# A change to a kernel

A Trainium2 kernel in raw Bass. Each change is traced through the code before it is run; then its result is given, and at the end why.

## The inputs

The reference program's inputs, by name, type and shape:

~~~text
x: float32 [1, 256, 512]
ctx_1024: float32 [1, 25088, 512]
L0_xattn_Wq: float32 [128, 512]
L0_xattn_bq: float32 [128]
L0_xattn_Wk: float32 [128, 512]
L0_xattn_bk: float32 [128]
L0_xattn_Wv: float32 [512, 512]
L0_xattn_bv: float32 [512]
L0_attn_W_kv_down: float32 [512, 128]
L0_attn_W_k_up: float32 [128, 512]
L0_attn_W_v_up: float32 [128, 512]
L0_attn_W_q: float32 [512, 512]
L0_attn_W_q_rope: float32 [512, 32]
L0_attn_W_k_rope: float32 [128, 32]
L0_attn_W_o: float32 [512, 512]
L0_ffn_gate_w: float32 [8, 512]
L0_ffn_wg: float32 [8, 512, 128]
L0_ffn_wu: float32 [8, 512, 128]
L0_ffn_wd: float32 [8, 128, 512]
~~~

## The kernel

This version passes the check below. Parts that the changes do not touch are left out, as marked.

~~~python
from contextlib import ExitStack
import concourse.bass as bass
from concourse import mybir
ALU = mybir.AluOpType
ACT = mybir.ActivationFunctionType
F32 = mybir.dt.float32
F32R = mybir.dt.float32r
BF16 = mybir.dt.bfloat16
U32 = mybir.dt.uint32
AX_X = mybir.AxisListType.X
P = 128
T = 256
D = 512
TILE = 2048
EPS = 1e-5
SC = 1.0 / float(P) ** 0.5
HALF = (slice(0, TILE // 2), slice(TILE // 2, TILE))
UNITS = [(0, list(range(8))), (1, list(range(4))), (0, list(range(8, 16)))] + \
    [(1, list(range(4 * k, 4 * k + 4))) for k in range(1, 4)]
NU = len(UNITS)
class Steps:
    def __init__(self, sem, names, inc=1):
        self.sem, self.names, self.inc, self.done = sem, list(names), inc, 0
        self.value = {n: inc * (i + 1) for i, n in enumerate(self.names)}
        assert len(self.value) == len(self.names)
    def of(self, name):
        return self.sem, self.value[name]
    def mark(self, name):
        assert self.names[self.done] == name, (self.names[self.done], name)
        self.done += 1
        return self.sem, self.inc
class Named:
    pass
def half(r):
    return slice(r * P, r * P + P)
def flat(t):
    return t.rearrange("p a b -> p (a b)")
def signals(nc, ctx, NB):
    def steps(name, names, inc=1):
        return Steps(ctx.enter_context(nc.semaphore("s_" + name)), names, inc)
    s = Named()
    tiles, last = range(NB), NB - 1
# ... lines 43 to 73 left out
    s.zh, s.zl, s.za = (steps(n, tiles) for n in ("zh", "zl", "za"))
    s.av, s.avh = (steps(n, range(NB - 2)) for n in ("av", "avh"))
    s.uph, s.upl = (steps(n, range(10)) for n in ("uph", "upl"))
    s.wqh, s.wql, s.woh, s.wol = (steps(n, range(2)) for n in ("wqh", "wql", "woh", "wol"))
    s.zs, s.zs1, s.zr = (steps(n, ["z"]) for n in ("zs", "zs1", "zr"))
    s.xb = steps("xb", range(2))
    s.av0, s.av1 = steps("av0", ["y"]), steps("av1", ["y"])
    s.ya = steps("ya", [0, (1, 0), (1, 1)])
    s.yt, s.yt_e, s.yt_l, s.xp = (steps(n, range(2)) for n in ("yt", "yt_e", "yt_l", "xp"))
    s.x1 = steps("x1", range(4))
    s.cs = steps("cs", range(2))
    s.hqh, s.hql, s.ck, s.ckv, s.qr, s.kr, s.k, s.v, s.ve = (
        steps(n, range(2)) for n in ("hqh", "hql", "ck", "ckv", "qr", "kr", "k", "v", "ve"))
    s.ka = steps("ka", [(0, 0), (0, 1), (0, 2), (0, 3), (1, 0), (1, 1), (1, 2), (1, 3)])
    s.rt = steps("rt", [(r, k) for r in range(2) for k in range(3)])
# ... lines 89 to 108 left out
def program(nc, x, ctxn, ctxt, wkt, wqt, wvt, bqk, bv, kvd, kup, vup, wq, qrope, krope, wo, gate, wg, wu, wd,
            cossin, ident, mask, iota, out):
    NB = ctxn.shape[0] // D
    last = NB - 1
    with ExitStack() as ctx:
        s = signals(nc, ctx, NB)
        def sb(name, shape, dt=F32):
            return ctx.enter_context(nc.sbuf_tensor(name, shape, dt))
        def several(name, n, shape, dt=F32):
            with ExitStack() as group:
                return [group.enter_context(nc.sbuf_tensor(f"{name}{i}", shape, dt)) for i in range(n)]
        def once(name, shape, dt=F32):
            with nc.sbuf_tensor(name, shape, dt) as t:
                return t
        ps = [ctx.enter_context(nc.psum_tensor(f"ps{i}", [P, 1024], F32)) for i in range(4)]
        def bank(i):
            return ps[i // 2][:, 512 * (i % 2):512 * (i % 2) + 512]
        bqk_s = sb("bqk_s", [P, 2])
        id_s = sb("id_s", [P, P])
        x_s = sb("x_s", [P, 2, D])
        h_s = sb("h_s", [P, 2, D])
        yTh = once("yTh", [P, 4, T], F32R)
# ... lines 131 to 133 left out
        yTl = once("yTl", [P, 4, T], F32R)
# ... lines 135 to 143 left out
        wvh = sb("wvh", [P, 4, D], F32R)
        aT, _ = several("aT", 2, [P, 4, T])
        aTl, aTh = several("aTs", 2, [P, 4, T], F32R)
        wvl = sb("wvl", [P, 4, D], F32R)
# ... lines 148 to 168 left out
        def sm(name, shape, dt=F32):
            return stream.enter_context(nc.sbuf_tensor(name, shape, dt))
# ... lines 171 to 177 left out
        wql = sm("wql", [P, 4, D], F32R)
# ... lines 179 to 190 left out
        wqh = once("wqh", [P, 4, D], F32R)
# ... lines 192 to 198 left out
        _, hqh, hql = several("hq", 3, [P, 4, T], F32R)
# ... lines 200 to 203 left out
        def sa(name, shape, dt=F32):
            return att.enter_context(nc.sbuf_tensor(name, shape, dt))
# ... lines 206 to 210 left out
        rt = rtx.enter_context(nc.sbuf_tensor("rt", [32, 3, 2, T], F32))
        cs2 = rtx.enter_context(nc.sbuf_tensor("cs2", [64, 2, T], F32))
# ... lines 213 to 223 left out
        x1, y_s = x_s, h_s
# ... lines 225 to 232 left out
        SB, TB = ((4, 6), (5, 7)), (0, 3)
        UB, IB = ((5, 7), (4, 0)), (3, 6)
        SIDES = ((2, slice(0, T)), (5, slice(T, D)))
        def stat(k, n=2):
            return st[:, k:k + n]
        def col(m, k, n=1):
            return st[:, 32 * (m % 2) + k:32 * (m % 2) + k + n]
        def raw_t(b):
            return raw1 if b == 1 else rawt
        def raw_n(b, k):
            return wst if (b, k) == (1, 1) else rawn[:, HALF[k]]
        def t_landed(b, k):
            return (s.dtb if b == 1 else s.dt)[k]
        def n_landed(b, k):
            return s.dn0 if k == 0 else s.dn1b if b == 1 else s.dn1
        def n_part(parts, spare, b, k):
            return spare[:, HALF[1]] if (b, k) == (last, 1) else parts[(2 * b + k) % 3][:]
        def up_turn(b):
            i = (b - 17) // 2
            return i if b >= 17 and b % 2 == 1 and i < len(ups) else None
        def chunks(bk):
            return bank(bk).rearrange("p (c n) -> p c n", c=4)
        def sbank(p, u):
            return bank(SB[p % 2][u])
        def weights_t(p, u):
            return (s.wta if (p, u) in s.wta.value else s.wtv).of((p, u))
        block = ctx.enter_context(nc.Block())
        @block.sync
        def _(e):
            def load_t(b, k):
                e.dma_start(raw_t(b)[:, HALF[k]], ctxt[b][:, HALF[k]]).then_inc(*t_landed(b, k).mark(b))
            def load_n(b, k):
                e.dma_start(raw_n(b, k), ctn[b][:, HALF[k]]).then_inc(*n_landed(b, k).mark(b))
            def t_split(b, k):
                e.wait_ge(*s.th.of((b, k)))
                e.wait_ge(*s.tl.of((b, k)))
            def n_split(b, k):
                e.wait_ge(*s.nh.of((b, k)))
                e.wait_ge(*s.nl.of((b, k)))
# ... lines 272 to 308 left out
                    e.dma_start(wq_s[:], wq).then_inc(*s.dwq2.mark("w"))
            n_split(last, 1)
            e.dma_start(wo_s[:], wo).then_inc(*s.dwo.mark("w"))
            wdp = [flat(wd[:, 2 * k:2 * k + 2, :]) for k in range(4)]
            e.wait_ge(*s.kp.of(last))
            e.dma_start(wds[0][:], wdp[0]).then_inc(*s.dwd[0].mark(0))
            e.wait_ge(*s.av1.of("y"))
            e.dma_start(wds[1][:], wdp[1]).then_inc(*s.dwd[1].mark(1))
            for k in range(2):
                e.wait_ge(*s.wdl.of(k))
                e.dma_start(wds[k][:], wdp[k + 2]).then_inc(*s.dwd[k].mark(k + 2))
            for i, (r, cols) in enumerate(((0, slice(0, D)), (1, SIDES[0][1]), (1, SIDES[1][1]))):
                e.wait_ge(*s.o.of(i))
                e.dma_start(outr[:, r, cols], o_s[:, r, cols]).then_inc(*s.dout.mark(i))
            e.wait_ge(*s.dout.of(2))
        @block.gpsimd
        def _(e):
            e.memset(wz[:], 0.0).then_inc(*s.wz.mark("wz"))
            e.memset(zacc[:], 0.0).then_inc(*s.pz.mark("zacc"))
            e.memset(one_s[:], 1.0).then_inc(*s.pz.mark("one"))
        @block.scalar
        def _(e):
            def copy(dst, src, scale=1.0):
                return e.activation(dst, src, ACT.Copy, scale=scale)
            def table(fn, c=1):
                return e.activation(sq[0:1, c:c + 1], sq[0:1, 0:1], fn)
            def split_t(b, k):
                e.wait_ge(*t_landed(b, k).of(b))
                if b == 1:
                    e.wait_ge(*s.kw.of(k))
                    e.wait_ge(*s.tl.of((0, k)))
                copy(th[:, HALF[k]], raw_t(b)[:, HALF[k]]).then_inc(*s.th.mark((b, k)))
            def split_n(b, k):
                e.wait_ge(*n_landed(b, k).of(b))
                if k == 0 and b >= 2:
                    e.wait_ge(*s.av.of(b - 2))
                if k == 1 and 1 <= b < last:
                    e.wait_ge(*s.avh.of(b - 1))
                copy(n_part(nh, th, b, k), raw_n(b, k)).then_inc(*s.nh.mark((b, k)))
            def key_part(b):
                e.wait_ge(*s.kp.of(b))
                e.activation(kph[:], bank(b % 2), ACT.Identity, bias=bqk_s[:, 1:2]).then_inc(*s.kph.mark(b))
            def weights(b):
                for g in range(2):
                    e.wait_ge(*s.s.of((b, g)))
                    if b and g == 0:
                        e.wait_ge(*s.zl.of(b - 1))
                        e.wait_ge(*s.za.of(b - 1))
                    gs = slice(512 * g, 512 * g + 512)
                    e.activation(zf[:, gs], bank(2 + g), ACT.Sigmoid, scale=SC).then_inc(*s.zf.mark((b, g)))
                e.wait_ge(*s.zf.of((b, 1)))
                copy(zh[b % 2][:], zf[:]).then_inc(*s.zh.mark(b))
            def query_weights(k):
                if k == 0:
                    e.wait_ge(*s.dwq2.of("w"))
                e.wait_ge(*s.th.of((last, k)))
                e.wait_ge(*s.tl.of((last, k)))
                n = slice(2 * k, 2 * k + 2)
                copy(flat(wqh[:, n]), flat(wq_s[:, n]), -0.125).then_inc(*s.wqh.mark(k))
            e.dma_start(wk_s[:], wkt).then_inc(*s.dwk.mark("w"))
            e.dma_start(id_s[:], ident).then_inc(*s.did.mark("w"))
            e.dma_start(bqk_s[:], bqk).then_inc(*s.dbk.mark("w"))
            e.wait_ge(*s.sq0.of("sq"))
# ... lines 372 to 380 left out
            e.wait_ge(*s.lnt.of(("first", 0)))
            copy(hT[:, :, 0:P], chunks(6), 2.0).then_inc(*s.lne_a.mark("first"))
            split_n(0, 0)
            split_t(1, 0)
# ... lines 385 to 402 left out
                    query_weights(0)
                i = up_turn(b)
                if i is not None:
                    e.wait_ge(*s.dup.of(i))
                    copy(ups[i][1], wst).then_inc(*s.uph.mark(i))
            weights(last)
            def sum_turned(r, bk):
                e.wait_ge(*s.yt.of(r))
                copy(yTh[:, :, half(r)], chunks(bk)).then_inc(*s.yt_e.mark(r))
            def output_weights(k):
                n = slice(2 * k, 2 * k + 2)
                copy(flat(woh[:, n]), flat(wo_s[:, n])).then_inc(*s.woh.mark(k))
            def root(m):
                e.wait_ge(*s.ln.of(("aggr", m)))
                e.activation(col(m, 14), col(m, 9), ACT.Sqrt, bias=eps_s[:]).then_inc(*s.lnq.mark(m))
            def key_copies(r, bk, part):
                src = bank(bk).rearrange("p (t n) -> p t n", t=4)
                for i in part:
                    copy(ka[64 * (i % 2):64 * (i % 2) + 32, i // 2::2, half(r)],
                         src[32 * i:32 * i + 32]).then_inc(*s.ka.mark((r, i)))
            def value_copy(r, bk):
                e.wait_ge(*s.v.of(r))
                copy(v_s[:, r, :], bank(bk)).then_inc(*s.ve.mark(r))
            def latent(r, bk):
                e.wait_ge(*s.ck.of(r))
                copy(ckv[:, half(r)], bank(bk)[:, 0:P]).then_inc(*s.ckv.mark(r))
            def query_copies(t, bk):
                e.wait_ge(*s.q.of(t))
                for i in (0, 2):
                    copy(qa[64 * (i % 2):64 * (i % 2) + 32, 2 * t + i // 2, :],
                         bank(bk)[32 * i:32 * i + 32, 0:T]).then_inc(*s.qaa.mark((t, i)))
            table(ACT.Sqrt)
            e.wait_ge(*s.av0.of("y"))
            copy(y_s[:, 0, :], bank(4)).then_inc(*s.ya.mark(0))
            sum_turned(0, 6)
            e.wait_ge(*s.dwo.of("w"))
            output_weights(0)
            root(0)
            e.wait_ge(*s.av1.of("y"))
            for w, cols in enumerate((slice(0, T), slice(T, D))):
                copy(y_s[:, 1, cols], bank(5)[:, cols]).then_inc(*s.ya.mark((1, w)))
            sum_turned(1, 7)
            output_weights(1)
            e.wait_ge(*s.dlate.of(9))
            for w, f in enumerate((-0.125, 1.0)):
                copy(cs2[:, w, :], cs_s[:], f).then_inc(*s.cs.mark(w))
            e.wait_ge(*s.lne_v.of(0))
            copy(hqh[:, :, half(0)], hT[:, :, half(0)]).then_inc(*s.hqh.mark(0))
            latent(0, 1)
            root(1)
            e.wait_ge(*s.lnt.of((1, 3)))
            copy(hT[:, 2:4, half(1)], chunks(7)[:, 2:4], 2.0).then_inc(*s.lne_a.mark(1))
            e.wait_ge(*s.lne_v.of(1))
            e.wait_ge(*s.lne_a.of(1))
            copy(hqh[:, :, half(1)], hT[:, :, half(1)]).then_inc(*s.hqh.mark(1))
            e.wait_ge(*s.k.of(0))
            key_copies(0, 4, range(1))
# ... lines 460 to 482 left out
            def weights_out(p, u):
                e.wait_ge(*s.tr.of((p, u)))
                if p >= 2:
                    e.wait_ge(*s.pv.of(p - 2))
                copy(wT[2 * (p % 2) + u][:], bank(TB[u])).then_inc(*s.wta.mark((p, u)))
# ... lines 488 to 508 left out
            def norm_high(r, bk):
                e.wait_ge(*s.lnt.of(2 + r))
                copy(hTh[:, :, half(r)], chunks(bk), 2.0).then_inc(*s.lneh.mark(r))
            def norm_full(r, bk):
                e.wait_ge(*s.lnel.of(r))
                copy(hT[:, :, half(r)], chunks(bk), 2.0).then_inc(*s.lne_a.mark(2 + r))
            def down_high(k):
                e.wait_ge(*s.dwd[k % 2].of(k))
                copy(flat(wdh[:, 2 * k:2 * k + 2]), wds[k % 2][:]).then_inc(*s.wdh.mark(k))
            def square(r, k):
                e.wait_ge(*s.gm.of((r, k)))
                if r:
                    e.wait_ge(*s.it.of((r - 1, k)))
                e.activation(g2[k][:], gm[k][:], ACT.Square).then_inc(*s.g2.mark((r, k)))
            def turned(r, k):
                e.wait_ge(*s.ti.of((r, k)))
                if r:
                    e.wait_ge(*s.wd.of((r - 1, k)))
                copy(ith[k][:], bank(IB[k])).then_inc(*s.ith.mark((r, k)))
# ... lines 528 to 546 left out
        def _(e):
            def split_t(b, k):
                n = HALF[k]
                e.wait_ge(*t_landed(b, k).of(b))
                e.wait_ge(*s.th.of((b, k)))
                if b == 1:
                    e.wait_ge(*(s.kl.of("kl") if k == 0 else s.kp.of(0)))
                e.tensor_tensor(tl[:, n], raw_t(b)[:, n], th[:, n], ALU.subtract).then_inc(*s.tl.mark((b, k)))
            def split_n(b, k):
                e.wait_ge(*n_landed(b, k).of(b))
                e.wait_ge(*s.nh.of((b, k)))
                if k == 0 and b >= 2:
                    e.wait_ge(*s.av.of(b - 2))
                if k == 1 and 1 <= b < last:
                    e.wait_ge(*s.avh.of(b - 1))
                if (b, k) == (last, 1):
                    e.wait_ge(*s.kp.of(last))
                e.tensor_tensor(n_part(nl, tl, b, k), raw_n(b, k), n_part(nh, th, b, k),
                                ALU.subtract).then_inc(*s.nl.mark((b, k)))
            def key_part(b):
                e.wait_ge(*s.kph.of(b))
                e.scalar_tensor_tensor(out=kpl[:], in0=bank(b % 2), scalar=bqk_s[:, 1:2], in1=kph[:],
                                       op0=ALU.add, op1=ALU.subtract).then_inc(*s.kpl.mark(b))
            def weights(b):
                e.wait_ge(*s.zh.of(b))
                e.tensor_tensor(zl[b % 2][:], zf[:], zh[b % 2][:], ALU.subtract).then_inc(*s.zl.mark(b))
            def weight_sum(b):
                e.wait_ge(*s.zf.of((b, 1)))
                e.wait_ge(*(s.za.of(b - 1) if b else s.pz.of("zacc")))
                e.tensor_tensor(zacc[:], zacc[:], zf[:], ALU.add).then_inc(*s.za.mark(b))
            def query_weights(k):
                n = slice(2 * k, 2 * k + 2)
                e.wait_ge(*s.wqh.of(k))
                e.scalar_tensor_tensor(out=flat(wql[:, n]), in0=flat(wq_s[:, n]), scalar=-0.125, in1=flat(wqh[:, n]),
                                       op0=ALU.mult, op1=ALU.subtract).then_inc(*s.wql.mark(k))
            e.memset(eps_s[:], EPS).then_inc(*s.eps.mark("eps"))
            e.memset(sq[:], 1.0).then_inc(*s.sq0.mark("sq"))
# ... lines 584 to 599 left out
            for r in range(2):
                e.tensor_scalar(h_s[:, r, :], x_s[:, r, :], mv[:, r, 0:1], stat(26 + r, 1),
                                ALU.subtract, ALU.mult).then_inc(*s.lnh.mark(("first", r)))
            e.wait_ge(*s.wkh.of("w"))
            e.tensor_tensor(wkl[:], wk_s[:], wkh[:], ALU.subtract).then_inc(*s.wkl.mark("w"))
            split_t(0, 0)
            e.wait_ge(*s.lnt.of(("first", 1)))
            e.tensor_scalar(hT[:, :, P:T], chunks(7), 2.0, None, ALU.mult).then_inc(*s.lne_v.mark("first"))
            split_t(0, 1)
            split_n(0, 0)
            e.wait_ge(*s.qph.of("q"))
            e.scalar_tensor_tensor(out=qpl[:], in0=bank(6)[:, 0:T], scalar=bqk_s[:, 0:1], in1=qph[:],
                                   op0=ALU.add, op1=ALU.subtract).then_inc(*s.qpl.mark("q"))
            key_part(0)
            split_t(1, 0)
            split_t(1, 1)
            for b in range(NB - 1):
# ... lines 617 to 629 left out
                if i is not None:
                    e.wait_ge(*s.uph.of(i))
                    e.tensor_tensor(ups[i][2], wst, ups[i][1], ALU.subtract).then_inc(*s.upl.mark(i))
            weights(last)
            weight_sum(last)
            e.wait_ge(*s.za.of(last))
            e.tensor_reduce(zsum[:], zacc[:].rearrange("p (j n) -> p n j", j=4), AX_X, ALU.add).then_inc(*s.zs.mark("z"))
            def sum_turned(r, bk):
                e.wait_ge(*s.yt_e.of(r))
                if r == 0:
                    e.wait_ge(*s.zs.of("z"))
                e.tensor_tensor(yTl[:, :, half(r)], chunks(bk), yTh[:, :, half(r)],
                                ALU.subtract).then_inc(*s.yt_l.mark(r))
            def output_weights(k):
                n = slice(2 * k, 2 * k + 2)
                e.wait_ge(*s.woh.of(k))
                e.tensor_tensor(flat(wol[:, n]), flat(wo_s[:, n]), flat(woh[:, n]), ALU.subtract).then_inc(*s.wol.mark(k))
            def norm_stats(m, bk):
                r = m % 2
                e.tensor_tensor(x1[:, r, :], bank(bk), x1[:, r, :], ALU.add).then_inc(*s.x1.mark(m))
                e.wait_ge(*s.x1.of(m))
                e.bn_stats(col(m, 0, 6), x1[:, r, :]).then_inc(*s.ln.mark(("stats", m)))
                e.wait_ge(*s.ln.of(("stats", m)))
                e.bn_aggr(col(m, 8, 2), col(m, 0, 6)).then_inc(*s.ln.mark(("aggr", m)))
                e.wait_ge(*s.ln.of(("aggr", m)))
                e.tensor_scalar(col(m, 12), col(m, 9), EPS, None, ALU.add).then_inc(*s.ln.mark(("eps", m)))
            def norm_rows(m):
                r = m % 2
                e.wait_ge(*s.lnq.of(m))
                e.reciprocal(col(m, 16), col(m, 14)).then_inc(*s.ln.mark(("rec", m)))
                e.wait_ge(*s.ln.of(("rec", m)))
                e.scalar_tensor_tensor(out=col(m, 18), in0=col(m, 12), scalar=col(m, 16), in1=col(m, 14),
                                       op0=ALU.mult, op1=ALU.add).then_inc(*s.ln.mark(("add", m)))
                e.wait_ge(*s.ln.of(("add", m)))
                e.reciprocal(col(m, 20), col(m, 18)).then_inc(*s.ln.mark(("inv", m)))
                e.wait_ge(*s.ln.of(("inv", m)))
                e.tensor_scalar(h_s[:, r, :], x1[:, r, :], col(m, 8), col(m, 20),
                                ALU.subtract, ALU.mult).then_inc(*s.lnh.mark(m))
            def query_low(r):
                e.wait_ge(*s.hqh.of(r))
                e.tensor_tensor(hql[:, :, half(r)], hT[:, :, half(r)], hqh[:, :, half(r)],
                                ALU.subtract).then_inc(*s.hql.mark(r))
            def rope(r, bk):
                n = half(r)
                e.wait_ge(*s.kr.of(r))
                if r == 0:
                    e.wait_ge(*s.cs.of(1))
                for k in range(2):
                    a = bank(bk)[32 * k:32 * k + 32, 0:T].rearrange("p (w n) -> p w n", w=2)
                    e.tensor_tensor(rt[:, k, :, n], a, cs2[32 * k:32 * k + 32, :, n],
                                    ALU.mult).then_inc(*s.rt.mark((r, k)))
                e.wait_ge(*s.rt.of((r, 1)))
                e.tensor_tensor(rt[:, 2, :, n], rt[:, 0, :, n], rt[:, 1, :, n], ALU.add).then_inc(*s.rt.mark((r, 2)))
            def spread(r, u):
                n = half(r)
                if u == 0:
                    e.wait_ge(*s.rt.of((r, 2)))
                d = qk[64 * u + 32:64 * u + 64, :, n].rearrange("p (w s) n -> p w s n", w=2)
                a = rt[:, 2, :, n].rearrange("p w (o n) -> p w o n", o=1).to_broadcast([32, 2, 8, P])
                e.tensor_copy(d, a).then_inc(*s.ro.mark((r, u)))
            def query_copies(t, bk):
                e.wait_ge(*s.q.of(t))
                for i in (1, 3):
                    e.tensor_copy(qa[64 * (i % 2):64 * (i % 2) + 32, 2 * t + i // 2, :],
                                  bank(bk)[32 * i:32 * i + 32, 0:T]).then_inc(*s.qav.mark((t, i)))
            sum_turned(0, 6)
            e.wait_ge(*s.zs1.of("z"))
            e.tensor_copy(zcol[:], bank(0)[:, 0:2]).then_inc(*s.zr.mark("z"))
            e.wait_ge(*s.zr.of("z"))
            e.wait_ge(*s.dlate.of(9))
            for r in range(2):
                e.scalar_tensor_tensor(out=x_s[:, r, :], in0=bv_s[:], scalar=zcol[:, r:r + 1], in1=x_s[:, r, :],
                                       op0=ALU.mult, op1=ALU.add).then_inc(*s.xb.mark(r))
            output_weights(0)
            e.wait_ge(*s.xp.of(0))
            e.wait_ge(*s.xb.of(1))
            norm_stats(0, 2)
            norm_rows(0)
            sum_turned(1, 7)
            e.wait_ge(*s.lnt.of(0))
            e.tensor_scalar(hT[:, :, half(0)], chunks(0), 2.0, None, ALU.mult).then_inc(*s.lne_v.mark(0))
            output_weights(1)
            query_low(0)
            e.wait_ge(*s.xp.of(1))
            norm_stats(1, 3)
            norm_rows(1)
            e.wait_ge(*s.lnt.of((1, 1)))
            e.tensor_scalar(hT[:, 0:2, half(1)], chunks(0)[:, 0:2], 2.0, None, ALU.mult).then_inc(*s.lne_v.mark(1))
            rope(0, 2)
            query_low(1)
# ... lines 720 to 726 left out
            def maxima(p):
                c = 4 // (UNITS[p][0] + 1)
                for u in range(2):
                    e.wait_ge(*s.ss.of((p, u)))
                    e.tensor_reduce(sm_s[:, 2 * p + u, 4:4 + c], sbank(p, u).rearrange("p (c n) -> p c n", c=c),
                                    AX_X, ALU.min).then_inc(*s.mx.mark((p, u)))
            def weights_out(p, u):
                e.wait_ge(*s.tr.of((p, u)))
                if p in (2, 3):
                    e.wait_ge(*s.pv.of(p - 2))
                e.tensor_copy(wT[2 * (p % 2) + u][:], bank(TB[u])).then_inc(*s.wtv.mark((p, u)))
            def sums(qt):
                p = max(p for p in range(NU) if UNITS[p][0] == qt)
                e.wait_ge(*s.ex.of((p, 1, 3 if qt == 0 else 1)))
                e.reciprocal(einv[:, qt, :], esum[:, qt, :]).then_inc(*s.rc.mark(("inv", qt)))
                e.wait_ge(*s.rc.of(("inv", qt)))
                e.tensor_copy(eexp, einv[:, qt, :].rearrange("p (h o) -> p h o", o=1).to_broadcast([P, 16, 32])
                              ).then_inc(*s.rc.mark(("wide", qt)))
            src = [bank(1 + qt).rearrange("p (t n) -> p t n", t=4) for qt in range(2)]
            r4 = rr[:].rearrange("p (t n) -> p t n", t=4)
            def out_high(qt):
                e.wait_ge(*s.rrs.of(qt))
                e.wait_ge(*s.pv.of(2 if qt == 0 else 5))
                e.tensor_tensor(aTh[:, :, half(qt)], src[qt], r4, ALU.mult).then_inc(*s.ah.mark(qt))
            def out_low(qt):
                n = half(qt)
                e.tensor_tensor(aT[:, :, n], src[qt], r4, ALU.mult).then_inc(*s.ae.mark(qt))
                e.wait_ge(*s.ae.of(qt))
                e.tensor_tensor(aTl[:, :, n], aT[:, :, n], aTh[:, :, n], ALU.subtract).then_inc(*s.al.mark(qt))
            maxima(0)
            query_copies(2, 2)
# ... lines 758 to 778 left out
            def norm_low(r, bk):
                n = half(r)
                e.wait_ge(*s.lneh.of(r))
                e.scalar_tensor_tensor(out=hTl[:, :, n], in0=chunks(bk), scalar=2.0, in1=hTh[:, :, n],
                                       op0=ALU.mult, op1=ALU.subtract).then_inc(*s.lnel.mark(r))
            def down_low(k):
                n = slice(2 * k, 2 * k + 2)
                e.wait_ge(*s.wdh.of(k))
                e.tensor_tensor(flat(wdl[:, n]), wds[k % 2][:], flat(wdh[:, n]), ALU.subtract).then_inc(*s.wdl.mark(k))
            def route(r, bk):
                e.wait_ge(*s.lg.of(r))
                e.tensor_copy(lg[:, r, :], bank(bk)[:, 0:8]).then_inc(*s.gt.mark(("copy", r)))
                e.wait_ge(*s.gt.of(("copy", r)))
                e.max(mx[:, r, :], lg[:, r, :]).then_inc(*s.gt.mark(("max", r)))
                e.wait_ge(*s.gt.of(("max", r)))
                e.max_index(ix[:, r, :], mx[:, r, :], lg[:, r, :]).then_inc(*s.gt.mark(("index", r)))
                e.wait_ge(*s.gt.of(("index", r)))
                e.tensor_copy(ixf[:, r:r + 1], ix[:, r, 0:1]).then_inc(*s.gt.mark(("float", r)))
                e.wait_ge(*s.gt.of(("float", r)))
                e.tensor_scalar(oh[:, r, :], io_s[:], ixf[:, r:r + 1], None, ALU.is_equal).then_inc(*s.gt.mark(("hot", r)))
            def square(r, k):
                hot = oh[:, r, 4 * k:4 * k + 4].rearrange("p (e o) -> p e o", o=1).to_broadcast([P, 4, P])
                e.wait_ge(*s.gu.of((r, k, 0)))
                if k == 0:
                    e.wait_ge(*s.gt.of(("hot", r)))
                if r:
                    e.wait_ge(*s.it.of((r - 1, k)))
                e.scalar_tensor_tensor(out=gm[k][:].rearrange("p (e n) -> p e n", e=4),
                                       in0=bank(UB[k][0]).rearrange("p (e n) -> p e n", e=4), scalar=0.0, in1=hot,
                                       op0=ALU.max, op1=ALU.mult).then_inc(*s.gm.mark((r, k)))
            def inter(r, k):
                e.wait_ge(*s.g2.of((r, k)))
                e.wait_ge(*s.gu.of((r, k, 1)))
                if r:
                    e.wait_ge(*s.ti.of((r - 1, k)))
                e.tensor_tensor(it[k][:], bank(UB[k][1]), g2[k][:], ALU.mult).then_inc(*s.it.mark((r, k)))
            def turned(r, k):
                e.wait_ge(*s.ith.of((r, k)))
                e.tensor_tensor(itl[k][:], bank(IB[k]), ith[k][:], ALU.subtract).then_inc(*s.itl.mark((r, k)))
            def result(i, r, step, b, cols):
                e.wait_ge(*s.wd.of(step))
                e.tensor_tensor(o_s[:, r, cols], b, x1[:, r, cols], ALU.add).then_inc(*s.o.mark(i))
            norm_low(0, 6)
            e.wait_ge(*s.wo.of(1))
# ... lines 823 to 848 left out
        def _(e):
            def mm(o, w, x, start, stop):
                return e.matmul(o, w, x, start=start, stop=stop)
            KEYS = [(wkh, th), (wkl, th), (wkh, tl)]
            def key(b, i, c):
                w, t = KEYS[i]
                return mm(bank(b % 2), w[:, c * P:(c + 1) * P], t[:, c * 512:(c + 1) * 512],
                          (i, c) == (0, 0), (i, c) == (2, 3))
            def keys(b):
                for i in range(3):
                    for c in range(4):
                        if c % 2 == 0 and i != 1:
                            e.wait_ge(*(s.th if i == 0 else s.tl).of((b, c // 2)))
                        m = key(b, i, c)
                m.then_inc(*s.kp.mark(b))
            def score(b, i, j):
                k, w = [(kph, qph), (kph, qpl), (kpl, qph)][i]
                return mm(bank(2 + j // 2)[:, T * (j % 2):T * (j % 2) + T], k[:, j * P:(j + 1) * P], w[:],
                          i == 0 and j % 2 == 0, i == 2 and j % 2 == 1)
            def scores(b):
                e.wait_ge(*s.kph.of(b))
                e.wait_ge(*s.zf.of((b - 1, 1)))
                for j in range(4):
                    for i in range(3):
                        if (i, j) == (2, 0):
                            e.wait_ge(*s.kpl.of(b))
                        m = score(b, i, j)
                    if j % 2:
                        m.then_inc(*s.s.mark((b, j // 2)))
            def value(b, j, r, i):
                z, parts, spare = [(zh, nh, th), (zl, nh, th), (zh, nl, tl)][i]
                n = n_part(parts, spare, b, j // 2)[:, (j % 2) * D:(j % 2) * D + D]
                return mm(bank(4 + r), z[b % 2][:, j * T + r * P:j * T + r * P + P], n,
                          (b, i, j) == (0, 0, 0), (b, i, j) == (last, 2, 3))
            def value_waits(b, k, i):
                if i == 0:
                    if k == 0:
                        e.wait_ge(*s.zh.of(b))
                    e.wait_ge(*s.nh.of((b, k)))
                elif i == 2:
                    e.wait_ge(*s.nl.of((b, k)))
                elif k == 0:
                    e.wait_ge(*s.zl.of(b))
            def values(b):
                for i in (0, 2, 1):
                    value_waits(b, 0, i)
                    for j in range(2 if b == 0 else 1):
                        for r in range(2):
# ... lines 897 to 902 left out
                for j in (2, 3):
                    for r in range(2):
                        for i in range(3):
                            if (j, r, i) in ((2, 0, 0), (2, 0, 2)):
                                value_waits(b, 1, i)
                            m = value(b, j, r, i)
                m.then_inc(*s.av.mark(b))
            def row_values(b, r, js, waits):
                for i in (0, 2, 1):
                    if waits:
                        value_waits(b, 0, i)
                    for j in (0, 1):
                        value(b, j, r, i)
                for j in js:
                    for i in range(3):
                        if waits and j == 2 and i != 1:
                            value_waits(b, 1, i)
                        m = value(b, j, r, i)
                return m
            def transposes(src, r, bk):
                for k in range(4):
                    m = e.transpose(bank(bk)[:, k * P:(k + 1) * P], src[:, r, k * P:(k + 1) * P], id_s[:])
                return m
            e.wait_ge(*s.wz.of("wz"))
# ... lines 927 to 959 left out
            for i in range(3):
                if i:
                    e.wait_ge(*(s.qpl.of("q") if i == 1 else s.kpl.of(0)))
                for j in range(4):
                    m = score(0, i, j)
# ... lines 965 to 978 left out
                keys(b + 1)
                if b < NB - 2:
                    values(b)
            row_values(last - 1, 0, (2, 3), True)
            scores(last)
            row_values(last - 1, 1, (2,), False)
            row_values(last, 0, (2, 3), True).then_inc(*s.av0.mark("y"))
            for i in range(3):
                value(last - 1, 3, 1, i)
            def project_v(r, bk):
                e.wait_ge(*s.yt_e.of(r))
                for i, (t, w) in enumerate(((yTh, wvh), (yTh, wvl), (yTl, wvh))):
                    if i == 2:
                        e.wait_ge(*s.yt_l.of(r))
                    for c in range(4):
                        m = mm(bank(bk), t[:, c, half(r)], w[:, c, :], (i, c) == (0, 0), (i, c) == (2, 3))
                m.then_inc(*s.xp.mark(r))
            def project(o, w, n):
                for c in range(4):
                    m = mm(o, w[:, c, :], hT[:, c, n], c == 0, c == 3)
                return m
            def latents(r, b_c, b_q, b_k, b_v):
                n = half(r)
                project(bank(b_c)[:, 0:P], kvd_s, n).then_inc(*s.ck.mark(r))
                e.wait_ge(*s.x1.of(r))
                project(bank(b_q)[:, 0:P], qr_s, n).then_inc(*s.qr.mark(r))
                e.wait_ge(*s.ckv.of(r))
                mm(bank(b_q)[:, P:T], kr_s[:], ckv[:, n], True, True).then_inc(*s.kr.mark(r))
                for t in range(4):
                    m = mm(bank(b_k)[:, P * t:P * t + P], kup_s[:, P * t:P * t + P], ckv[:, n], t == 0, t == 3)
                m.then_inc(*s.k.mark(r))
                values_up(r, b_v, 0)
            def values_up(r, b_v, k):
                w = slice(T * k, T * k + T)
                return mm(bank(b_v)[:, w], ckv[:, half(r)], vup_s[:, w], k == 0, k == 1)
            def query(t, bk):
                n = half(t)
                for i, (w, h) in enumerate(((wqh, hqh), (wql, hqh), (wqh, hql))):
                    if t == 0:
                        for step in ((s.hqh, s.wqh), (s.wql,), (s.hql,))[i]:
                            e.wait_ge(*step.of(1))
                    for c in range(4):
                        m = mm(bank(bk)[:, 0:T], w[:, c, n], h[:, c, :], (i, c) == (0, 0), (i, c) == (2, 3))
                m.then_inc(*s.q.mark(t))
            e.wait_ge(*s.ya.of(0))
            transposes(y_s, 0, 6).then_inc(*s.yt.mark(0))
            for i in (0, 2, 1):
                value(last, 0, 1, i)
            e.wait_ge(*s.zs.of("z"))
            e.wait_ge(*s.pz.of("one"))
            for r in range(2):
                m = mm(bank(0)[:, r:r + 1], zsum[:, half(r)], one_s[:], True, True)
            m.then_inc(*s.zs1.mark("z"))
            e.wait_ge(*s.upl.of(1))
            e.wait_ge(*s.zf.of((last, 1)))
            project_v(0, 2)
            for j in (1, 2, 3):
                for i in range(3):
                    m = value(last, j, 1, i)
            m.then_inc(*s.av1.mark("y"))
            for k in range(4):
                if k % 2 == 0:
                    e.wait_ge(*s.ya.of((1, k // 2)))
                m = e.transpose(bank(7)[:, k * P:(k + 1) * P], y_s[:, 1, k * P:(k + 1) * P], id_s[:])
            m.then_inc(*s.yt.mark(1))
            e.wait_ge(*s.lnh.of(0))
            e.wait_ge(*s.zr.of("z"))
            transposes(h_s, 0, 0).then_inc(*s.lnt.mark(0))
            project_v(1, 3)
            e.wait_ge(*s.lne_v.of(0))
            latents(0, 1, 2, 4, 6)
            e.wait_ge(*s.lnh.of(1))
            for k in range(4):
                e.transpose(bank(0 if k < 2 else 7)[:, k * P:(k + 1) * P], h_s[:, 1, k * P:(k + 1) * P],
                            id_s[:]).then_inc(*s.lnt.mark((1, k)))
            values_up(0, 6, 1).then_inc(*s.v.mark(0))
            e.wait_ge(*s.lne_v.of(1))
            e.wait_ge(*s.lne_a.of(1))
            latents(1, 5, 7, 3, 0)
            values_up(1, 0, 1).then_inc(*s.v.mark(1))
            query(0, 1)
            query(1, 5)
            e.wait_ge(*s.rt.of((0, 2)))
            query(2, 2)
            def head_scores(p):
                qt, heads = UNITS[p]
                n = P * (qt + 1)
                for i, h in enumerate(heads):
                    u, k = h % 2, i // 2
                    rows = slice(64 * u, 64 * u + 64)
                    mm(sbank(p, u)[:, n * k:n * k + n], qa[rows, h // 2, half(qt)], ka[rows, h // 2, 0:n],
                       i < 2, False)
                c = 512 // n
                for u in range(2):
                    o = sbank(p, u).rearrange("p (c n) -> p c n", c=c)[:, :, n - P:n]
                    mm(o, mk_s[:, 1, :], mk_s[:, 0:1, :].to_broadcast([P, c, P]), False, True).then_inc(*s.ss.mark((p, u)))
            def weights_turn(p):
                for u in range(2):
                    e.wait_ge(*s.ex.of((p, u, 4 // (UNITS[p][0] + 1) - 1)))
                    if p:
                        e.wait_ge(*weights_t(p - 1, u))
                    for c in range(4):
                        m = e.transpose(bank(TB[u])[:, c * P:c * P + P], w_s[2 * (p % 2) + u][:, c * P:c * P + P], id_s[:])
                    m.then_inc(*s.tr.mark((p, u)))
            def head_values(p):
                qt, heads = UNITS[p]
                for kt in range(qt + 1):
                    for i, h in enumerate(heads):
                        u, t, d = h % 2, h // 4, 32 * (h % 4)
                        c = (i // 2) * (qt + 1) + kt
                        m = mm(bank(1 + qt)[d:d + 32, t * P:t * P + P], v_s[:, kt, 32 * h:32 * h + 32],
                               wT[2 * (p % 2) + u][:, c * P:c * P + P], (t, kt) == (0, 0), (t, kt) == (3, qt))
                m.then_inc(*s.pv.mark(p))
            def sums_spread(qt, bk):
                e.wait_ge(*s.rc.of(("wide", qt)))
                for t in range(4):
                    m = mm(bank(bk)[:, P * t:P * t + P], eexp[:, 4 * t:4 * t + 4, :].rearrange("p h o -> p (h o)"),
                           id_s[:], t == 0, t == 3)
                m.then_inc(*s.rr.mark(qt))
            def project_o(r, bk):
                n = half(r)
                e.wait_ge(*s.ah.of(r))
                for i, (t, w) in enumerate(((aTh, woh), (aTh, wol), (aTl, woh))):
                    if i == 2:
                        e.wait_ge(*s.al.of(r))
                    for c in range(4):
                        m = mm(bank(bk), t[:, c, n], w[:, c, :], (i, c) == (0, 0), (i, c) == (2, 3))
                m.then_inc(*s.wo.mark(r))
# ... lines 1107 to 1144 left out
            def logits(r, bk):
                e.wait_ge(*s.lne_a.of(2 + r))
                for c in range(4):
                    m = mm(bank(bk)[:, 0:8], hT[:, c, half(r)], gate_s[:, c, :], c == 0, c == 3)
                m.then_inc(*s.lg.mark(r))
            def experts_up(r, k, j):
                wh, wl = ((wgh, wgl), (wuh, wul))[j]
                n = 0
                for c in range(4):
                    for w, h in ((wh, hTh), (wl, hTh), (wh, hTl)):
                        n += 1
                        m = mm(bank(UB[k][j]), h[:, c, half(r)], flat(w[:, c, 4 * k:4 * k + 4, :]), n == 1, n == 12)
                m.then_inc(*s.gu.mark((r, k, j)))
            def turn(r, k):
                e.wait_ge(*s.it.of((r, k)))
                for c in range(4):
                    m = e.transpose(bank(IB[k])[:, c * P:c * P + P], it[k][:, c * P:c * P + P], id_s[:])
                m.then_inc(*s.ti.mark((r, k)))
            def down(r, k, o, cols, wait_weights=False):
                e.wait_ge(*s.ith.of((r, k)))
                e.wait_ge(*s.itl.of((r, k)))
                for i in range(4):
                    x_ = 4 * k + i
                    if wait_weights and i % 2 == 0:
                        e.wait_ge(*s.wdl.of(x_ // 2))
                    n = half(i)
                    for j, (t, w) in enumerate(((ith, wdh), (ith, wdl), (itl, wdh))):
                        m = mm(o, t[k][:, n], w[:, x_, cols], (x_, j) == (0, 0), (x_, j) == (7, 2))
                return m
# ... lines 1174 to 1212 left out
def kernel(**inputs):
# ... lines 1214 to 1219 left out
    def chunked(w):
        return c(w.reshape(4, P, -1).transpose(1, 0, 2))
# ... lines 1222 to 1224 left out
    def swapped(w):
        s = np.concatenate([w[:, 16:], w[:, :16]], 1)
        return np.concatenate([w, s, w, s], 1)
# ... lines 1228 to 1232 left out
    arrays = {
# ... lines 1234 to 1255 left out
        "iota": c(np.tile(np.arange(8, dtype=np.float32), (P, 1))),
# ... lines 1257 to 1259 left out
    for name, a in arrays.items():
        feed[f"in_{name}"] = a
        args.append(nc.dram_tensor(f"in_{name}", a.shape, mybir.dt.from_np(a.dtype), kind="ExternalInput").ap())
    args.append(nc.dram_tensor("out_0", (1, T, D), F32, kind="ExternalOutput").ap())
# ... lines 1264 to 1267 left out
~~~

## The check

Each version is built for the chip and then run in the instruction-level simulator with its race detector on. The run must end, and the outputs must be finite and agree with the reference within bounds. A version can fail by a data race, a semaphore race, a deadlock, NaN or inf, wrong values, a read of memory that it has not written, or a refusal by the build. The simulator fills memory that was never written with NaN and refuses most reads of bytes that still belong to an earlier tile. The race detector takes semaphore waits and drains, with what follows from them, as order. Queue order serves between TensorE's matmuls and transposes, except in the row-tile case below; on another engine it does not order a compute instruction's write after an earlier compute instruction's read, whatever the distance. It also counts as data races, when nothing orders them, two engines on one PSUM bank and 32-partition quadrant, reads included; two matmuls from different row tiles of one tiling mode into one bank and quadrant; and two Pool instructions in which different Q7 cores both read or both write the same 16 partitions, the cores being counted from each operand's start partition. A wait on an engine's compute instruction covers its earlier compute instructions. Most reads of SBUF or PSUM bytes last written under another tensor's name are refused, padding included.

## Change 1, to the kernel above

~~~diff
--- before.py
+++ after.py
@@ -79,7 +79,8 @@
     s.xb = steps("xb", range(2))
     s.av0, s.av1 = steps("av0", ["y"]), steps("av1", ["y"])
     s.ya = steps("ya", [0, (1, 0), (1, 1)])
-    s.yt, s.yt_e, s.yt_l, s.xp = (steps(n, range(2)) for n in ("yt", "yt_e", "yt_l", "xp"))
+    s.yt, s.yt_e, s.yt_l = (steps(n, [0, (1, 0), (1, 1)]) for n in ("yt", "yt_e", "yt_l"))
+    s.xp = steps("xp", range(2))
     s.x1 = steps("x1", range(4))
     s.cs = steps("cs", range(2))
     s.hqh, s.hql, s.ck, s.ckv, s.qr, s.kr, s.k, s.v, s.ve = (
@@ -406,9 +407,9 @@
                     e.wait_ge(*s.dup.of(i))
                     copy(ups[i][1], wst).then_inc(*s.uph.mark(i))
             weights(last)
-            def sum_turned(r, bk):
-                e.wait_ge(*s.yt.of(r))
-                copy(yTh[:, :, half(r)], chunks(bk)).then_inc(*s.yt_e.mark(r))
+            def sum_turned(step, r, c, bk):
+                e.wait_ge(*s.yt.of(step))
+                copy(yTh[:, c, half(r)], chunks(bk)[:, c]).then_inc(*s.yt_e.mark(step))
             def output_weights(k):
                 n = slice(2 * k, 2 * k + 2)
                 copy(flat(woh[:, n]), flat(wo_s[:, n])).then_inc(*s.woh.mark(k))
@@ -434,14 +435,15 @@
             table(ACT.Sqrt)
             e.wait_ge(*s.av0.of("y"))
             copy(y_s[:, 0, :], bank(4)).then_inc(*s.ya.mark(0))
-            sum_turned(0, 6)
+            sum_turned(0, 0, slice(0, 4), 6)
             e.wait_ge(*s.dwo.of("w"))
             output_weights(0)
             root(0)
             e.wait_ge(*s.av1.of("y"))
             for w, cols in enumerate((slice(0, T), slice(T, D))):
                 copy(y_s[:, 1, cols], bank(5)[:, cols]).then_inc(*s.ya.mark((1, w)))
-            sum_turned(1, 7)
+            for w in range(2):
+                sum_turned((1, w), 1, slice(2 * w, 2 * w + 2), (7, 4)[w])
             output_weights(1)
             e.wait_ge(*s.dlate.of(9))
             for w, f in enumerate((-0.125, 1.0)):
@@ -634,12 +636,18 @@
             weight_sum(last)
             e.wait_ge(*s.za.of(last))
             e.tensor_reduce(zsum[:], zacc[:].rearrange("p (j n) -> p n j", j=4), AX_X, ALU.add).then_inc(*s.zs.mark("z"))
-            def sum_turned(r, bk):
-                e.wait_ge(*s.yt_e.of(r))
+            def sum_turned(r):
                 if r == 0:
+                    e.wait_ge(*s.yt_e.of(0))
                     e.wait_ge(*s.zs.of("z"))
-                e.tensor_tensor(yTl[:, :, half(r)], chunks(bk), yTh[:, :, half(r)],
-                                ALU.subtract).then_inc(*s.yt_l.mark(r))
+                    e.tensor_tensor(yTl[:, :, half(r)], chunks(6), yTh[:, :, half(r)],
+                                    ALU.subtract).then_inc(*s.yt_l.mark(0))
+                else:
+                    for w in range(2):
+                        c = slice(2 * w, 2 * w + 2)
+                        e.wait_ge(*s.yt_e.of((1, w)))
+                        e.tensor_tensor(yTl[:, c, half(r)], chunks((7, 4)[w])[:, c], yTh[:, c, half(r)],
+                                        ALU.subtract).then_inc(*s.yt_l.mark((1, w)))
             def output_weights(k):
                 n = slice(2 * k, 2 * k + 2)
                 e.wait_ge(*s.woh.of(k))
@@ -692,7 +700,7 @@
                 for i in (1, 3):
                     e.tensor_copy(qa[64 * (i % 2):64 * (i % 2) + 32, 2 * t + i // 2, :],
                                   bank(bk)[32 * i:32 * i + 32, 0:T]).then_inc(*s.qav.mark((t, i)))
-            sum_turned(0, 6)
+            sum_turned(0)
             e.wait_ge(*s.zs1.of("z"))
             e.tensor_copy(zcol[:], bank(0)[:, 0:2]).then_inc(*s.zr.mark("z"))
             e.wait_ge(*s.zr.of("z"))
@@ -705,7 +713,7 @@
             e.wait_ge(*s.xb.of(1))
             norm_stats(0, 2)
             norm_rows(0)
-            sum_turned(1, 7)
+            sum_turned(1)
             e.wait_ge(*s.lnt.of(0))
             e.tensor_scalar(hT[:, :, half(0)], chunks(0), 2.0, None, ALU.mult).then_inc(*s.lne_v.mark(0))
             output_weights(1)
@@ -879,7 +887,7 @@
                 z, parts, spare = [(zh, nh, th), (zl, nh, th), (zh, nl, tl)][i]
                 n = n_part(parts, spare, b, j // 2)[:, (j % 2) * D:(j % 2) * D + D]
                 return mm(bank(4 + r), z[b % 2][:, j * T + r * P:j * T + r * P + P], n,
-                          (b, i, j) == (0, 0, 0), (b, i, j) == (last, 2, 3))
+                          (b, i, j) == (0, 0, 0), (b, r, i, j) in ((last, 0, 1, 3), (last, 1, 2, 3)))
             def value_waits(b, k, i):
                 if i == 0:
                     if k == 0:
@@ -917,7 +925,15 @@
                     for i in range(3):
                         if waits and j == 2 and i != 1:
                             value_waits(b, 1, i)
-                        m = value(b, j, r, i)
+                        value(b, j, r, i)
+            def last_values(r):
+                for i in (0, 2, 1):
+                    for j in range(4):
+                        if j == 0:
+                            value_waits(last, 0, i)
+                        if j == 2 and i != 1:
+                            value_waits(last, 1, i)
+                        m = value(last, j, r, i)
                 return m
             def transposes(src, r, bk):
                 for k in range(4):
@@ -982,15 +998,15 @@
             row_values(last - 1, 0, (2, 3), True)
             scores(last)
             row_values(last - 1, 1, (2,), False)
-            row_values(last, 0, (2, 3), True).then_inc(*s.av0.mark("y"))
+            last_values(0).then_inc(*s.av0.mark("y"))
             for i in range(3):
                 value(last - 1, 3, 1, i)
+            value(last, 0, 1, 0)
             def project_v(r, bk):
-                e.wait_ge(*s.yt_e.of(r))
                 for i, (t, w) in enumerate(((yTh, wvh), (yTh, wvl), (yTl, wvh))):
-                    if i == 2:
-                        e.wait_ge(*s.yt_l.of(r))
                     for c in range(4):
+                        if i != 1 and c % 2 == 0:
+                            e.wait_ge(*(s.yt_l if i else s.yt_e).of((1, c // 2) if r else 0))
                         m = mm(bank(bk), t[:, c, half(r)], w[:, c, :], (i, c) == (0, 0), (i, c) == (2, 3))
                 m.then_inc(*s.xp.mark(r))
             def project(o, w, n):
@@ -1014,16 +1030,23 @@
             def query(t, bk):
                 n = half(t)
                 for i, (w, h) in enumerate(((wqh, hqh), (wql, hqh), (wqh, hql))):
-                    if t == 0:
-                        for step in ((s.hqh, s.wqh), (s.wql,), (s.hql,))[i]:
-                            e.wait_ge(*step.of(1))
                     for c in range(4):
                         m = mm(bank(bk)[:, 0:T], w[:, c, n], h[:, c, :], (i, c) == (0, 0), (i, c) == (2, 3))
                 m.then_inc(*s.q.mark(t))
+            def first_query(r, part):
+                for i in part:
+                    w, h = ((wqh, hqh), (wql, hqh), (wqh, hql))[i]
+                    if r == 0 and i < 2:
+                        e.wait_ge(*(s.wqh, s.wql)[i].of(1))
+                    if i != 1:
+                        e.wait_ge(*(s.hql if i else s.hqh).of(r))
+                    for c in range(4):
+                        m = mm(bank(1)[:, half(r)], w[:, c, 0:P], h[:, c, half(r)], (r, i, c) == (0, 0, 0), (r, i, c) == (1, 2, 3))
+                return m
             e.wait_ge(*s.ya.of(0))
             transposes(y_s, 0, 6).then_inc(*s.yt.mark(0))
-            for i in (0, 2, 1):
-                value(last, 0, 1, i)
+            value(last, 0, 1, 2)
+            value(last, 0, 1, 1)
             e.wait_ge(*s.zs.of("z"))
             e.wait_ge(*s.pz.of("one"))
             for r in range(2):
@@ -1031,32 +1054,38 @@
             m.then_inc(*s.zs1.mark("z"))
             e.wait_ge(*s.upl.of(1))
             e.wait_ge(*s.zf.of((last, 1)))
+            value(last, 1, 1, 0)
             project_v(0, 2)
-            for j in (1, 2, 3):
+            value(last, 1, 1, 1)
+            value(last, 1, 1, 2)
+            for j in (2, 3):
                 for i in range(3):
                     m = value(last, j, 1, i)
             m.then_inc(*s.av1.mark("y"))
             for k in range(4):
                 if k % 2 == 0:
                     e.wait_ge(*s.ya.of((1, k // 2)))
-                m = e.transpose(bank(7)[:, k * P:(k + 1) * P], y_s[:, 1, k * P:(k + 1) * P], id_s[:])
-            m.then_inc(*s.yt.mark(1))
+                m = e.transpose(bank(7 if k < 2 else 4)[:, k * P:(k + 1) * P], y_s[:, 1, k * P:(k + 1) * P], id_s[:])
+                if k % 2:
+                    m.then_inc(*s.yt.mark((1, k // 2)))
             e.wait_ge(*s.lnh.of(0))
             e.wait_ge(*s.zr.of("z"))
             transposes(h_s, 0, 0).then_inc(*s.lnt.mark(0))
             project_v(1, 3)
             e.wait_ge(*s.lne_v.of(0))
             latents(0, 1, 2, 4, 6)
+            first_query(0, (0,))
             e.wait_ge(*s.lnh.of(1))
             for k in range(4):
                 e.transpose(bank(0 if k < 2 else 7)[:, k * P:(k + 1) * P], h_s[:, 1, k * P:(k + 1) * P],
                             id_s[:]).then_inc(*s.lnt.mark((1, k)))
             values_up(0, 6, 1).then_inc(*s.v.mark(0))
+            first_query(0, (1, 2))
             e.wait_ge(*s.lne_v.of(1))
             e.wait_ge(*s.lne_a.of(1))
             latents(1, 5, 7, 3, 0)
             values_up(1, 0, 1).then_inc(*s.v.mark(1))
-            query(0, 1)
+            first_query(1, range(3)).then_inc(*s.q.mark(0))
             query(1, 5)
             e.wait_ge(*s.rt.of((0, 2)))
             query(2, 2)
~~~

### Trace

1. The hunks, in order.
   - `signals`: `yt`, `yt_e`, `yt_l` go from `range(2)` to `[0, (1, 0), (1, 1)]`; `xp` is kept.
   - Scalar `sum_turned(step, r, c, bk)`: row 1 is copied in two parts, chunks 0:2 from bank 7 and chunks 2:4 from bank 4.
   - Vector `sum_turned(r)`: the same split into `yTl`.
   - `value`: the stop flag for r=0 moves to (i, j) = (1, 3).
   - `row_values` loses its result; `last_values` is added.
   - PE tail: row-1 values of the last block are moved, and `project_v` waits per chunk pair.
   - `query` loses its t==0 waits; `first_query` fills bank 1 by halves.
   - Row 1 transposes go to banks 7 and 4; `first_query` is called in three places.

2. Semaphore names. The marks of `yt` are 0 after the `transposes(y_s, 0, 6)`, then (1, 0) at k=1 and (1, 1) at k=3. Those of `yt_e` come from ACT: `sum_turned(0, ...)`, then w=0 and w=1. Those of `yt_l` come from DVE: 0, then the w loop. Values are 1, 2, 3 in each, in the list's order, each from one engine. No printed line still asks for `.of(1)` on these three. Lines left out cannot be checked for that.

3. Does anyone still use the result of `row_values`? Its two remaining calls, `row_values(last - 1, 0, (2, 3), True)` and `row_values(last - 1, 1, (2,), False)`, drop it. The call that used it became `last_values(0).then_inc(...)`, and the `return m` there is bound. This closes.

4. `last_values(0)`, by hand. For i=0: wait zh(last) and nh(last,0), j=0,1, wait nh(last,1), j=2,3. For i=2: wait nl(last,0), j=0,1, wait nl(last,1), j=2,3. For i=1: wait zl(last), j=0..3, whose `th` half was covered at i=0. That is 12 products, ending at (i, j) = (1, 3), which matches the stop test `(last, 0, 1, 3)`. No start falls here, since only b=0 has one.

5. Can nl(last,1) before zl(last) deadlock? The vector `split_n(last, 1)` waits for `dn1`, `nh` and `kp(last)`. The last comes from `keys(last)`, issued in the PE loop before this point. `zl(last)` needs `zh`, which needs `zf`, which needs `scores(last)`, also earlier. Whichever order DVE takes, nothing in either chain needs a later PE instruction.

6. Row 1 of the last block: (0,i=0) right after `value(last - 1, 3, 1, i)`; (0,2), (0,1) after the transposes; (1,0) before `project_v(0, 2)`; (1,1), (1,2) after it; then j=2,3 with three each. That makes 3+3+6 = 12, none twice, and (3,2) is last, as its stop flag says. All operands were waited for by `last_values(0)`. `project_v(0, 2)` writes bank 2, so the open group in bank 5 keeps its written-bits. Bank 2 is free by `s.zf.of((last, 1))`, which still precedes it.

7. Bank 4 is the new target. Who used it last? The group of r=0, read by `copy(y_s[:, 0, :], bank(4)).then_inc(*s.ya.mark(0))`. PE waits `s.ya.of(0)` before its first y transposes, well before k=2 and k=3 write bank 4 columns 256:512. ACT's bank 7 read after yt=2 may run beside the PE write of bank 4, which is another bank.
   DVE reads bank 7 after yt_e(1,0), by which time ACT has left it; it reads bank 4 only after yt_e(1,1). The PSUM collision rule in the Trainium skill (PSUM page) counts bank × quadrant, reads included, and no two engines share one here.

8. Who writes banks 4 and 7 next? `latents(0, 1, 2, 4, 6)` writes bank 4 with `kup_s`, after `project_v(1, 3)`. There c=0 and c=2 wait yt_e(1,0), yt_e(1,1) for i=0, and yt_l(1,0), yt_l(1,1) for i=2. Both readers are therefore finished. Bank 7 is written by the h_s transposes at k=2,3, later still and after lnh(1). The i=1 pass reads only `yTh`, already covered. In the call with r=0 each wait is repeated on name 0, which is harmless.

9. Could DVE write `h_s` row 1 (the same buffer as `y_s`) while PE transposes it? `norm_rows(1)` follows `sum_turned(1)`, whose last wait yt_e(1,1) follows yt(1,1). Ordered.
   A cycle over lnt(0)? DVE's `sum_turned(1)` precedes its wait for lnt(0); PE issues the transposes of lnt(0) after lnh(0), which DVE marks earlier. ACT's chain needs only av1 and yt. No cycle.

10. Bank 1 in `first_query(0, (0,))`. The earlier tenant is `ck(0)` at columns 0:128, read by `latent(0, 1)`; PE waits `s.ckv.of(0)` inside `latents(0, ...)` before this call. DVE's `query_copies(0, ...)` depends on q(0), marked later. So the bank is free.

11. Accumulation in bank 1. Start is true only at (r,i,c) = (0,0,0), which by the Trainium skill (PSUM page) clears the bits of the whole 2 KiB bank. Columns 0:128 then take 12 products: 4 in the first call, 8 in the second. Between the calls PE writes banks 0, 7 and 6; between the second and third it writes 5, 7, 3 and 0. None is bank 1, so no start clears partial sums. At r=1, columns 128:256 have clear bits, overwrite first, then add; 12 products again. The old output was `[:,0:T]`, so the layout is the same.

12. Operands of `first_query`. r=0 waits wqh(1), hqh(0), wql(1), hql(0); r=1 waits hqh(1) and hql(1). ACT writes `hqh` half 1 while PE may read half 0: disjoint columns. `query(1, 5)` and `query(2, 2)` lost no cover, as the r=1 call has waited for both halves. Shapes are 128×128 stationary and 128×128 moving into 128×128 of PSUM, legal sizes.

13. Deadlock in the earlier calls? hqh(0) precedes `latent(0, 1)` on ACT, so ckv(0) already implies it. hql(0) is `query_low(0)`, before DVE's xp(1) wait, and needs only lne_v(0), woh(1) and hqh(0). wqh(1) and wql(1) are marked in lines left out; wqh(0) is printed inside the scalar loop, and wql(1) must already come before what waits for q(0). A DVE placement that also needed kr(1) first would have blocked the old `query(0, 1)` only if it needed q(0); the printed lines show no such placement. After these calls PE goes to the lnt(1,k) transposes and `latents(1, ...)`, which no wait in the first two calls requires.

14. Correction to the last part of step 13: the placement that would now hang is wql(1) marked on DVE after a wait for kr(1) or another result of `latents(1, ...)`. The weights are staged from `wq_s`, whose scalar half runs in the block loop, so such a placement is not indicated, though those lines are unseen.

15. Weighing. No fault has been met. The riskiest new access is the transpose into bank 4, closed in front by `s.ya.of(0)` and behind by the yt_l(1,1) wait in `project_v(1, 3)`. The split group in bank 1 is next, closed by its single start and no other bank-1 writer between. The remaining doubt is the hidden place of wql(1). The forecast is a pass.

Verdict before the run: it passes the check (chance of passing: 90 in 100).

### Result

The version passed the check.

## Why change 1 passed

A near version failed with a data race:

~~~text
PsumBankConflict: PSUM bank conflict (core 0): Activation READ(ps2) and the earlier PE WRITE(ps2) both use PSUM bank 5, partitions 0-31, and nothing orders them: the earlier instruction is PE instruction #2407 and engine Activation is only synchronized with PE instructions through #2404.
Prior Instruction I-6279 :  PE Matmult out=[dt.float32@ps2_set+768:[[1024, 128], [1, 256]]] in=[dt.float32r@tl_set+1792:[[2048, 128], [1, 256]], dt.float32r@zh0_set+896:[[1024, 128], [1, 128]]] start_tensor_calc=False stop_tensor_calc=True tile_size=(128, 128) tile_position=(0, 0)  update:S[s_av1]++1
[cut]
~~~

From that version to this one (the hunks that bear on the fault; 5 others are left out):

~~~diff
--- before.py
+++ after.py
@@ -78,8 +78,8 @@
     s.zs, s.zs1, s.zr = (steps(n, ["z"]) for n in ("zs", "zs1", "zr"))
     s.xb = steps("xb", range(2))
-    s.av0, s.av1 = steps("av0", ["y"]), steps("av1", range(2))
+    s.av0, s.av1 = steps("av0", ["y"]), steps("av1", ["y"])
     s.ya = steps("ya", [0, (1, 0), (1, 1)])
-    s.yt, s.yt_e = (steps(n, [0, (1, 0), (1, 1)]) for n in ("yt", "yt_e"))
-    s.yt_l, s.xp = (steps(n, range(2)) for n in ("yt_l", "xp"))
+    s.yt, s.yt_e, s.yt_l = (steps(n, [0, (1, 0), (1, 1)]) for n in ("yt", "yt_e", "yt_l"))
+    s.xp = steps("xp", range(2))
     s.x1 = steps("x1", range(4))
     s.cs = steps("cs", range(2))
@@ -440,9 +440,9 @@
             output_weights(0)
             root(0)
+            e.wait_ge(*s.av1.of("y"))
             for w, cols in enumerate((slice(0, T), slice(T, D))):
-                e.wait_ge(*s.av1.of(w))
                 copy(y_s[:, 1, cols], bank(5)[:, cols]).then_inc(*s.ya.mark((1, w)))
             for w in range(2):
-                sum_turned((1, w), 1, slice(2 * w, 2 * w + 2), 7)
+                sum_turned((1, w), 1, slice(2 * w, 2 * w + 2), (7, 4)[w])
             output_weights(1)
             e.wait_ge(*s.dlate.of(9))
@@ -878,9 +884,9 @@
                     if j % 2:
                         m.then_inc(*s.s.mark((b, j // 2)))
-            def value(b, j, r, i, cols=slice(0, D)):
+            def value(b, j, r, i):
                 z, parts, spare = [(zh, nh, th), (zl, nh, th), (zh, nl, tl)][i]
-                n = n_part(parts, spare, b, j // 2)[:, (j % 2) * D:(j % 2) * D + D][:, cols]
-                return mm(bank(4 + r)[:, cols], z[b % 2][:, j * T + r * P:j * T + r * P + P], n,
-                          (b, i, j) == (0, 0, 0), (b, r, i, j) == (last, 0, 1, 3) or (b, r, i, j, cols.stop) == (last, 1, 2, 3, D))
+                n = n_part(parts, spare, b, j // 2)[:, (j % 2) * D:(j % 2) * D + D]
+                return mm(bank(4 + r), z[b % 2][:, j * T + r * P:j * T + r * P + P], n,
+                          (b, i, j) == (0, 0, 0), (b, r, i, j) in ((last, 0, 1, 3), (last, 1, 2, 3)))
             def value_waits(b, k, i):
                 if i == 0:
@@ -1053,24 +1056,21 @@
             e.wait_ge(*s.zf.of((last, 1)))
             value(last, 1, 1, 0)
-            project_v(0, 2, range(3)).then_inc(*s.xp.mark(0))
+            project_v(0, 2)
             value(last, 1, 1, 1)
             value(last, 1, 1, 2)
-            for i in range(3):
-                value(last, 2, 1, i)
-            for w, cols in enumerate((slice(0, T), slice(T, D))):
+            for j in (2, 3):
                 for i in range(3):
-                    m = value(last, 3, 1, i, cols)
-                m.then_inc(*s.av1.mark(w))
+                    m = value(last, j, 1, i)
+            m.then_inc(*s.av1.mark("y"))
             for k in range(4):
                 if k % 2 == 0:
                     e.wait_ge(*s.ya.of((1, k // 2)))
-                m = e.transpose(bank(7)[:, k * P:(k + 1) * P], y_s[:, 1, k * P:(k + 1) * P], id_s[:])
+                m = e.transpose(bank(7 if k < 2 else 4)[:, k * P:(k + 1) * P], y_s[:, 1, k * P:(k + 1) * P], id_s[:])
                 if k % 2:
                     m.then_inc(*s.yt.mark((1, k // 2)))
-            project_v(1, 3, (0,))
             e.wait_ge(*s.lnh.of(0))
             e.wait_ge(*s.zr.of("z"))
             transposes(h_s, 0, 0).then_inc(*s.lnt.mark(0))
-            project_v(1, 3, (1, 2)).then_inc(*s.xp.mark(1))
+            project_v(1, 3)
             e.wait_ge(*s.lne_v.of(0))
             latents(0, 1, 2, 4, 6)
~~~

The tightest place is the hand-over of row 1 from PE to ACT in bank 5. `for j in (2, 3):` issues the last six products over the whole bank, and only the final one carries `m.then_inc(*s.av1.mark("y"))`. ACT takes one `e.wait_ge(*s.av1.of("y"))` before both half copies, so PE has finished with bank 5 before the first read. The next printed write there is in `latents(1, 5, 7, 3, 0)`, behind `s.lne_a.of(1)`, which ACT marks after both copies.

The near version split the last products by columns and marked `av1` per half. Its ACT waited `s.av1.of(w)` and could read the first half while three products of the second half were still to come. The message fits: ACT is synchronized through #2404, the third product of the first half, while #2407 writes `ps2_set+768`, columns 256:512 of bank 5. Disjoint columns do not help: the deciding rule, in the message and in the Trainium skill's PSUM page, is bank and 32-partition quadrant.

The same rule bears on the transposes. The near version put all four in bank 7 while ACT could read the first pair; that is likely a second conflict, but not run. `bank(7 if k < 2 else 4)` keeps the pairs apart, and `s.ya.of(0)` frees bank 4 first.

On a chip. No chip run of this version is shown, and a pass in the simulator leaves that open.

The trace in hindsight. The forecast was right. Steps 7 and 8 closed the bank 7 and bank 4 hand-over correctly. Step 6 counted the 12 row-1 products but never tied ACT's reads of bank 5 to the single `av1` mark, the place where the near version failed.

Step 9 is false in "ACT's chain needs only av1 and yt": before that wait ACT also waits `s.dwo.of("w")` and, in `root(0)`, `s.ln.of(("aggr", m))`. The latter needs xp(0), issued by PE before av1, so no cycle follows.

Step 13 is false in "After these calls PE goes to the lnt(1,k) transposes": `first_query(0, (1, 2))` is issued after them.

Steps 13 and 14 rested on left-out lines for the place of wql(1); the pass settles that doubt.

To carry over. When a PSUM hand-over is split into column halves so that a reader can start early, check whether the later half is still written in the same bank and quadrant. The earlier half's semaphore does not order the reader after the later half's matmuls.
